# A change to a kernel

A Trainium2 kernel in raw Bass. Each change is traced through the code before it is run; then its result is given, and at the end why.

## The inputs

From the reference program:

~~~python
kernel_name = 'mk_seq_preln_d1_jaxref_r8_da4def'
_drawn_inputs = setup_inputs
def setup_inputs(seed: int=0):
    np.random.seed(seed)
    _w = jnp.asarray
    def _L0_attn_setup():
        import jax, jax.numpy as jnp
        import numpy as np
        DIM = 128
        DIM_HEAD = 64
        HEADS = DIM // DIM_HEAD
        WINDOW = 32
        EPS = 1e-05
        def _rotate_half(x):
            x1, x2 = jnp.split(x, 2, axis=-1)
            return jnp.concatenate((-x2, x1), axis=-1)
        key = jax.random.key(seed)
        k0, k1, k2 = jax.random.split(key, 3)
        B, T = (2, 256)
        x = jax.random.normal(k0, (B, T, DIM), dtype=jnp.float32)
        ln_w = jnp.ones((DIM,), dtype=jnp.float32)
        ln_b = jnp.zeros((DIM,), dtype=jnp.float32)
        w_qkv = jax.random.normal(k1, (3 * DIM, DIM), dtype=jnp.float32) * (1.0 / np.sqrt(DIM))
        w_out = jax.random.normal(k2, (DIM, DIM), dtype=jnp.float32) * (1.0 / np.sqrt(DIM))
        return {'x': x, 'ln_w': ln_w, 'ln_b': ln_b, 'w_qkv': w_qkv, 'w_out': w_out}
    _L0_attn_in = _L0_attn_setup()
    def _L0_ffn_setup():
        import jax, jax.numpy as jnp
        import numpy as np
        E, H, I, K = (8, 128, 256, 2)
        B, S = (4, 256)
        key = jax.random.key(seed)
        k1, k2, k3, k4 = jax.random.split(key, 4)
        x = jax.random.normal(k1, (B, S, H), dtype=jnp.float32)
        router_w = jax.random.uniform(k2, (E, H), dtype=jnp.float32, minval=-1.0, maxval=1.0) / np.sqrt(H).astype(np.float32)
        w13 = jax.random.normal(k3, (E, H, 2 * I), dtype=jnp.float32) * 0.02
        w2 = jax.random.normal(k4, (E, I, H), dtype=jnp.float32) * 0.02
        return {'x': x, 'router_w': router_w, 'w13': w13, 'w2': w2}
    _L0_ffn_in = _L0_ffn_setup()
    _d = {'L0_attn_x': _L0_attn_in['x'], 'L0_attn_ln_w': _L0_attn_in['ln_w'], 'L0_attn_ln_b': _L0_attn_in['ln_b'], 'L0_attn_w_qkv': _L0_attn_in['w_qkv'], 'L0_attn_w_out': _L0_attn_in['w_out'], 'L0_ffn_router_w': _L0_ffn_in['router_w'], 'L0_ffn_w13': _L0_ffn_in['w13'], 'L0_ffn_w2': _L0_ffn_in['w2']}
    _x0 = _d['L0_attn_x']
    _d['L0_attn_x'] = jax.random.normal(jax.random.fold_in(jax.random.key(seed), 1), (4, 1024, 128), dtype=_x0.dtype)
    del _x0
    return _d
def setup_inputs(seed=0):
    import zlib
    import numpy as np
    out = dict(_drawn_inputs(seed))
    spreads = {'L0_attn_ln_w': (1.0, 0.2), 'L0_attn_ln_b': (0.0, 0.1)}
    factors = {'L0_ffn_router_w': 8.0, 'L0_ffn_w13': 8.0, 'L0_ffn_w2': 8.0}
    for name, (base, spread) in spreads.items():
        noise = np.random.default_rng([zlib.crc32(name.encode()), seed]).standard_normal(out[name].shape)
        drawn = base * np.exp(spread * noise) if base else spread * noise
        out[name] = jnp.asarray(drawn.astype(out[name].dtype))
    for name, factor in factors.items():
        out[name] = (out[name] * factor).astype(out[name].dtype)
    return out
~~~

## The kernel

This version passes the check below.

~~~python
import numpy as np
import concourse.bass as bass
from concourse import mybir
from contextlib import ExitStack
BATCH, SEQ, DIM = 4, 1024, 128
HEADS, HEAD, BLOCK = 2, 64, 32
EXPERTS, HIDDEN = 8, 256
P = 128
HALF = 512
TPH = HALF // P
TPB = SEQ // P
HALVES = BATCH * SEQ // HALF
TOKENS = BATCH * SEQ
REGION = TOKENS + P
MOE_TILES = 2 * TOKENS // P + EXPERTS - 1
ROW = DIM + 2
NOWHERE = 4 * TOKENS
WEIGHTS, CONSTS = 8 * 16, 5 * 16
EPS = 1e-5
MASKED = -1e30
def program(nc, x, ln_w, ln_b, w_qk_t, w_rot_t, w_v_in, w_out_t, router_t, w13, w2, cos, sin, ident_in,
            small_in, row_in, squares_in, out):
    F32, F32R, BF16, I32 = mybir.dt.float32, mybir.dt.float32r, mybir.dt.bfloat16, mybir.dt.int32
    ACT, ALU, AX = mybir.ActivationFunctionType, mybir.AluOpType, mybir.AxisListType
    E = EXPERTS
    expert_rows = nc.dram_tensor("expert_rows", [E * REGION + P, ROW], F32).ap()
    results = nc.dram_tensor("results", [2 * TOKENS, DIM], F32).ap()
    ctx = ExitStack()
    with ctx:
        def sb(name, shape, dt=F32):
            return ctx.enter_context(nc.sbuf_tensor(name, shape, dt))
        def sem(name):
            return ctx.enter_context(nc.semaphore(name))
        ident = sb("ident", [P, P])
        squares = sb("squares", [P, 4 * P])
        squares_bf = sb("squares_bf", [P, 4, P], BF16)
        ident_bf = squares_bf[:, 0, :]
        before_bf = squares_bf[:, 1, :]
        ones_bf = squares_bf[:, 2, :]
        mask_bf = squares_bf[:, 3, :].rearrange("p (a c) -> p a c", a=2)
        small = sb("small", [P, 2 * E])
        rows = sb("rows", [1, E * E + MOE_TILES * E + MOE_TILES])
        lnw = sb("lnw", [P, 1])
        lnb = sb("lnb", [P, 1])
        w_qk = sb("w_qk", [P, 2 * DIM])
        w_v = sb("w_v", [P, DIM])
        w_vo = sb("w_vo", [P, HEADS, DIM])
        w_rot = sb("w_rot", [P, 2 * DIM])
        w_o = sb("w_o", [P, DIM])
        w_r = sb("w_r", [P, E])
        w13_split = sb("w13_split", [P, E, 2, 2 * HIDDEN], F32R)
        w2_sb = sb("w2_sb", [P, E, 2, DIM])
        cos_sb = sb("cos_sb", [P, SEQ])
        sin_sb = sb("sin_sb", [P, SEQ])
        pad_rows = sb("pad_rows", [P, ROW])
        minus_half = sb("minus_half", [P, TPB])
        x_t = sb("x_t", [P, TPB, DIM])
        stat1 = sb("stat1", [P, TPB, 6])
        mv1 = sb("mv1", [P, TPB, 2])
        co = sb("co", [P, 9, TPB])
        var12, r12, m_r12, y_bias, var1, r1, m_r1, s_scale, s_bias = (co[:, n, :] for n in range(9))
        y_n = sb("y_n", [P, TPB, DIM])
        s_t = sb("s_t", [P, TPB, DIM])
        xn_t = sb("xn_t", [P, BLOCK + SEQ])
        q_t = sb("q_t", [P, SEQ])
        k_t = sb("k_t", [P, BLOCK + SEQ])
        rope = sb("rope", [P, 4, HALF])
        vo = sb("vo", [P, 2, TPH, HEADS, DIM])
        prob = sb("prob", [P, HEADS * TPH, 64])
        prob_t = sb("prob_t", [P, HEADS * TPH, 2, P])
        smax = sb("smax", [P, HEADS * TPH])
        ssum = sb("ssum", [P, HEADS * TPH])
        srec = sb("srec", [P, HEADS * TPH])
        x2 = sb("x2", [P, 2, TPH, DIM])
        x2_all = sb("x2_all", [P, TOKENS // P, DIM])
        stat2 = sb("stat2", [P, TPH, 6])
        mv2 = sb("mv2", [P, TPH, 2])
        ve2 = sb("ve2", [P, TPH])
        r2 = sb("r2", [P, TPH])
        rowbuf = sb("rowbuf", [P, 2, 2, TPH, ROW])
        x3_t = sb("x3_t", [P, HALF])
        slots = sb("slots", [P, 2, 2, TPH], I32)
        lg = sb("lg", [P, TPH, E])
        ex = sb("ex", [P, TPH, E])
        t8 = [sb(f"t8_{n}", [P, TPH, E]) for n in range(8)]
        t1 = [sb(f"t1_{n}", [P, TPH]) for n in range(10)]
        base = sb("base", [P, E])
        slot_f = sb("slot_f", [P, 2, TPH])
        chosen = sb("chosen", [P, TPH, E], BF16)
        run = sb("run", [P, E])
        tb = [sb(f"tb_{n}", [1, E]) for n in range(5)]
        tb_i = sb("tb_i", [1, 2, E], I32)
        tbe = sb("tbe", [1, E, E])
        tbj = [sb(f"tbj_{n}", [1, MOE_TILES, E]) for n in range(2)]
        tj = [sb(f"tj_{n}", [1, MOE_TILES]) for n in range(3)]
        pad_at = sb("pad_at", [1, E], I32)
        tile_row = sb("tile_row", [1, MOE_TILES], I32)
        tile_exp = sb("tile_exp", [1, MOE_TILES], I32)
        XB = 8
        xg = sb("xg", [P, XB, ROW])
        xg_t = sb("xg_t", [P, 2, 2, P], F32R)
        gate = sb("gate", [P, 2, HIDDEN])
        hid = sb("hid", [P, 2, HIDDEN])
        hid_t = sb("hid_t", [P, 2, 2, P])
        y_sb = sb("y_sb", [P, XB, DIM])
        res = sb("res", [P, BATCH, TPB, 2, DIM])
        w13_sb = res[:].rearrange("p b t k d -> p (b t k d)")[:, 0:E * 2 * HIDDEN].rearrange("p (e n) -> p e n", e=E)
        ps = ctx.enter_context(nc.psum_tensor("ps", [P, 8, 512], F32))
        names = """waited x2_free weights consts w_loaded w_high w_split low_ready x_loaded x_used ln1_var y_coef ln1_coef yn_ready s_ready xT_mm xT_ev q_mm k_mm
            q_read k_read q_ready k_ready values_mm0 values_mm1 values_ev0 values_ev1 sc_mm sc_max sc_sub sc_exp sc_tr
            vo_mm ao_mm x2_ready ln2_var ln2_coef x3_ready x3_copied place_ready x3T_mm x3T_ev lg_mm lg_sub
            lg_exp chosen_ready pos_mm slots_ready x2_stored0 x2_stored1 scattered
            row_2_ready pool_chain pads_known tables padded zeroed halo squares_ready
            g_mm g_silu h_ready hT_mm hT_ev y_mm y_ev
            gT_mm gT_ev
            half_summed summed out_stored  pads_ready""".split()
        S = {n: sem(n) for n in names}
        x2_stored = [S["x2_stored0"], S["x2_stored1"]]
        values_mm = [S["values_mm0"], S["values_mm1"]]
        values_ev = [S["values_ev0"], S["values_ev1"]]
        xg_loaded = [sem(f"xg_loaded{n}") for n in range(XB)]
        y_stored = [sem(f"y_stored{n}") for n in range(XB)]
        res_loaded = [sem(f"res_loaded{b}") for b in range(BATCH)]
        def wait_apart(eng, semaphore, value):
            eng.wait_ge(semaphore, value)
            eng.sem_inc(S["waited"], 1)
        class Chain:
            def __init__(self, eng, name, length):
                self.eng, self.n = eng, length
                self.sems = [sem(f"{name}{k}") for k in range(length)]
            def turn(self, count):
                assert self.n == len(self.sems), (self.n, len(self.sems))
                self.count, self.n = count, 0
            def did(self, ins):
                ins.then_inc(self.sems[self.n], 1)
            def due(self, apart=False):
                (wait_apart if apart else type(self.eng).wait_ge)(self.eng, self.sems[self.n], self.count)
                self.n += 1
            def link(self, ins, apart=False):
                self.did(ins)
                self.due(apart)
        def kept(eng, count):
            return count if isinstance(count, int) else eng.snap(count)
        def read_table(eng, table, start, count, largest):
            _, values = nc.values_load_multi_w_load_instructions(
                table[0:1, bass.ds(start, count)], engines=[eng.engine], min_val=0, max_val=largest,
                skip_runtime_bounds_check_because="the table's entries are clamped when it is made")
            return values
        def run_halves(eng, front, step):
            def two(i, first, last):
                c1, c2 = kept(eng, i + 1), kept(eng, i + 2)
                step(i, 0, None if first else kept(eng, i), c1, c2)
                step(i + 1, 1, c1, c2, None if last else kept(eng, i + 3))
            front(0, 0, 1)
            two(0, True, False)
            with eng.Fori(1, BATCH - 1) as c:
                two(c * 2, False, False)
            two(HALVES - 2, False, True)
        def last_pair(i):
            return isinstance(i, int) and i >= HALVES - 2
        x_h = x.rearrange("b (t p) d -> b p t d", p=P)
        res_h = results.rearrange("(b t p k) d -> b p t k d", t=TPB, p=P, k=2)
        out_h = out.rearrange("b (t p) d -> b p t d", p=P)
        block = ctx.enter_context(nc.Block())
        @block.sync
        def _(sp):
            sp.dma_start(x_t[:], x_h[0]).then_inc(S["x_loaded"], 16)
            for dst, src in ((ident, ident_in), (w_v, w_v_in), (w_o, w_out_t), (lnw, ln_w), (lnb, ln_b),
                             (w_qk, w_qk_t), (w_rot, w_rot_t), (w_r, router_t)):
                sp.dma_start(dst[:], src).then_inc(S["weights"], 16)
            for dst, src in ((cos_sb, cos), (sin_sb, sin), (squares, squares_in), (small, small_in), (rows, row_in)):
                sp.dma_start(dst[:], src).then_inc(S["consts"], 16)
            sp.dma_start(w13_sb, w13.rearrange("e p n -> p e n")).then_inc(S["w_loaded"], 16)
            sp.dma_start(w2_sb[:], w2.rearrange("e (c p) n -> p e c n", p=P)).then_inc(S["w_loaded"], 16)
            def store_x2(i, h, n):
                sp.wait_ge(S["x2_ready"], n)
                sp.dma_start(x2_all[:, bass.ds(i * TPH, TPH), :], x2[:, h]).then_inc(x2_stored[h], 16)
                sp.wait_ge(x2_stored[h], i // 2 * 16 + 16)
                sp.sem_inc(S["x2_free"], 1)
            def step(i, h, n0, n, n1):
                if h == 0 and not last_pair(i):
                    sp.wait_ge(S["x_used"], (i // 2 + 1) * 2)
                    sp.dma_start(x_t[:], x_h[bass.ds(i // 2 + 1, 1)].rearrange("b p t d -> p (b t) d"))\
                        .then_inc(S["x_loaded"], 16)
                store_x2(i, h, n)
            run_halves(sp, lambda i, h, n: None, step)
            sp.wait_ge(S["pads_known"], 1)
            sp.wait_ge(S["pads_ready"], 3)
            for at in read_table(sp, pad_at, 0, E, (E - 1) * REGION + TOKENS):
                sp.dma_start(expert_rows[bass.ds(at, P), :], pad_rows[:]).then_inc(S["padded"], 16)
            sp.dma_start(expert_rows[E * REGION:E * REGION + P, :], pad_rows[:]).then_inc(S["padded"], 16)
            sp.wait_ge(S["tables"], 1)
            first_rows = read_table(sp, tile_row, 0, XB, E * REGION)
            sp.wait_ge(S["scattered"], HALVES * 2 * TPH * 16)
            sp.wait_ge(S["padded"], 16 * (E + 1))
            def load_rows(at, n):
                sp.dma_start(xg[:, n, :], expert_rows[bass.ds(at, P), :]).then_inc(xg_loaded[n], 16)
            for n, at in enumerate(first_rows):
                load_rows(at, n)
            with sp.Fori(1, MOE_TILES // XB) as m:
                for n, at in enumerate(read_table(sp, tile_row, m * XB, XB, E * REGION)):
                    sp.wait_ge(y_stored[n], m * 16)
                    load_rows(at, n)
            full = MOE_TILES // XB
            for n, at in enumerate(read_table(sp, tile_row, full * XB, MOE_TILES - full * XB, E * REGION)):
                sp.wait_ge(y_stored[n], full * 16)
                load_rows(at, n)
            for n in range(XB):
                sp.wait_ge(y_stored[n], 16 * len(range(n, MOE_TILES, XB)))
            for b in range(BATCH):
                sp.dma_start(res[:, b], res_h[b]).then_inc(res_loaded[b], 16)
            for b in range(BATCH):
                for part in range(2):
                    sp.wait_ge(S["summed"], 2 * b + part + 1)
                    t = slice(part * TPH, (part + 1) * TPH)
                    sp.dma_start(out_h[b][:, t, :], x2_all[:, b * TPB + part * TPH:b * TPB + (part + 1) * TPH, :])\
                        .then_inc(S["out_stored"], 16)
            sp.wait_ge(S["out_stored"], 16 * 2 * BATCH)
        @block.gpsimd
        def _(pool):
            pool.memset(minus_half[:], -0.5).then_inc(S["pool_chain"], 1)
            pool.memset(prob_t[:], 0.0).then_inc(S["zeroed"], 1)
            pool.memset(run[:], 0.0).then_inc(S["zeroed"], 1)
            for k in range(2):
                for h in range(2):
                    pool.iota(rowbuf[:, h, k, :, DIM:DIM + 1].bitcast(I32), pattern=[[2 * P, TPH], [0, 1]],
                              base=2 * (h * HALF) + k - 2 * SEQ, channel_multiplier=2).then_inc(S["pool_chain"], 1)
            pool.wait_ge(S["pool_chain"], 5)
            pool.memset(pad_rows[:, 0:DIM], 0.0).then_inc(S["pads_ready"], 1)
            pool.memset(pad_rows[:, DIM + 1:ROW], 0.0).then_inc(S["pads_ready"], 1)
            pool.iota(pad_rows[:, DIM:DIM + 1].bitcast(I32), pattern=[[0, 1]], base=NOWHERE,
                      channel_multiplier=0).then_inc(S["pads_ready"], 1)
            ln1 = Chain(pool, "roots1_link", 7)
            ln2 = Chain(pool, "roots2_link", 1)
            def roots1(n_b):
                ln1.turn(n_b)
                var, mean = mv1[:, :, 1], mv1[:, :, 0]
                wait_apart(pool, S["ln1_var"], n_b)
                ln1.did(pool.tensor_scalar(var12, var, 1.0 + EPS, EPS * EPS, ALU.mult, ALU.add))
                ln1.due(apart=True)
                ln1.link(pool.tensor_tensor(r12, var12, minus_half[:], ALU.pow), apart=True)
                ln1.link(pool.tensor_tensor(m_r12, mean, r12, ALU.mult), apart=True)
                pool.tensor_scalar(y_bias, m_r12, -1.0, None, ALU.mult).then_inc(S["y_coef"], 1)
                ln1.link(pool.tensor_scalar(var1, var, EPS, None, ALU.add), apart=True)
                ln1.link(pool.tensor_tensor(r1, var1, minus_half[:], ALU.pow), apart=True)
                ln1.link(pool.tensor_tensor(m_r1, mean, r1, ALU.mult), apart=True)
                ln1.link(pool.tensor_scalar(s_scale, r1, 1.0, None, ALU.add), apart=True)
                pool.tensor_scalar(s_bias, m_r1, -1.0, None, ALU.mult).then_inc(S["ln1_coef"], 1)
            def rotate_q(h, n):
                wait_apart(pool, S["q_read"], n)
                pool.tensor_tensor(q_t[:, h * HALF:(h + 1) * HALF], rope[:, 0, :], rope[:, 1, :],
                                   ALU.add).then_inc(S["q_ready"], 1)
            def step(i, h, n0, n, n1):
                ln2.turn(n)
                wait_apart(pool, S["ln2_var"], n)
                ln2.link(pool.tensor_scalar(ve2[:], mv2[:, :, 1], EPS, None, ALU.add), apart=True)
                pool.tensor_tensor(r2[:], ve2[:], minus_half[:, 0:TPH], ALU.pow).then_inc(S["ln2_coef"], 1)
                if n1 is not None:
                    rotate_q(1 - h, n1)
                if h == 0 and not last_pair(i):
                    roots1(kept(pool, i // 2 + 2))
                if n0 is not None:
                    dispatch(1 - h, n0)
                place = rowbuf[:, h, :, :, DIM:DIM + 1].bitcast(I32).rearrange("p k t o -> p (k t) o")
                pool.tensor_scalar(place, place, 2.0 * SEQ, None, ALU.add).then_inc(S["place_ready"], 1)
                if n0 is not None:
                    wait_apart(pool, S["scattered"], 2 * TPH * 16 * i)
            def dispatch(h, n):
                wait_apart(pool, S["place_ready"], n)
                wait_apart(pool, S["x3_ready"], n)
                wait_apart(pool, S["x3_copied"], n)
                wait_apart(pool, S["slots_ready"], n)
                for k in range(2):
                    for t in range(TPH):
                        pool.indirect_dma_start(
                            expert_rows[:, :], bass.IndirectOffsetOnAxis(ap=slots[:, h, k, t:t + 1], axis=0),
                            rowbuf[:, h, k, t, :], None).then_inc(S["scattered"], 16)
            roots1(1)
            run_halves(pool, lambda i, h, n: rotate_q(h, n), step)
            dispatch(1, HALVES)
            def store(n):
                pool.indirect_dma_start(
                    results[:, :], bass.IndirectOffsetOnAxis(ap=xg[:, n, DIM:DIM + 1].bitcast(I32), axis=0),
                    y_sb[:, n, :], None, bounds_check=2 * TOKENS - 1, oob_is_err=False).then_inc(y_stored[n], 16)
            with pool.Fori(0, MOE_TILES // XB) as m:
                for n in range(XB):
                    wait_apart(pool, S["y_ev"], m * XB + n + 1)
                    store(n)
            for j in range(MOE_TILES // XB * XB, MOE_TILES):
                pool.wait_ge(S["y_ev"], j + 1)
                store(j % XB)
        @block.tensor
        def _(pe):
            mm, tr = pe.matmul, pe.transpose
            def transpose_x(h, n):
                pe.wait_ge(S["yn_ready"], n)
                for t in range(TPH):
                    last = tr(ps[:, 0, t * P:(t + 1) * P], y_n[:, h * TPH + t, :], ident[:])
                last.then_inc(S["xT_mm"], 1)
            def project(h, c, done):
                xt = xn_t[:, BLOCK + h * HALF:BLOCK + (h + 1) * HALF]
                mm(ps[:, 2 + 2 * c, :], w_qk[:, c * DIM:(c + 1) * DIM], xt, start=True, stop=True)
                mm(ps[:, 3 + 2 * c, :], w_rot[:, c * DIM:(c + 1) * DIM], xt, start=True, stop=True).then_inc(done, 1)
            def project_v(h, s, n):
                pe.wait_ge(S["k_read" if s else "q_read"], n)
                for t in range(TPH):
                    at = (BLOCK if s == 0 else 0) + h * HALF + t * P
                    last = mm(ps[:, 2 + 2 * s + t // 2, t % 2 * 2 * DIM:(t % 2 + 1) * 2 * DIM],
                              xn_t[:, at:at + P], w_vo[:].rearrange("p a d -> p (a d)"), start=True, stop=True)
                last.then_inc(values_mm[s], 1)
            def scores(i, h, n):
                pe.wait_ge(S["q_ready"], n)
                pe.wait_ge(S["k_ready"], n)
                for a in range(HEADS):
                    first = 1 if h == 0 else 0
                    if first:
                        mm(ps[:, a, 0:64], ident_bf, mask_bf[:, 0, :], start=True, stop=True)
                    mm(ps[:, a, 64 * first:64 * TPH], ident_bf,
                       mask_bf[:, 1:2, :].to_broadcast([P, TPH - first, 64]), start=not first, stop=True,
                       skip_group_check=True)
                for t in range(TPH):
                    for g in range(P // BLOCK):
                        at = h * HALF + t * P + g * BLOCK
                        for a in range(HEADS):
                            last = mm(ps[g * BLOCK:(g + 1) * BLOCK, a, t * 64:(t + 1) * 64],
                                      q_t[a * HEAD:(a + 1) * HEAD, at:at + BLOCK],
                                      k_t[a * HEAD:(a + 1) * HEAD, at:at + 2 * BLOCK],
                                      start=False, stop=True, skip_group_check=True)
                last.then_inc(S["sc_mm"], 1)
            def values(i, h, n):
                pe.wait_ge(S["sc_tr"], n)
                for t in range(TPH):
                    for a in range(HEADS):
                        for s in range(2):
                            last = mm(ps[:, 1, t * P:(t + 1) * P], prob_t[:, a * TPH + t, 1 - s, :],
                                      vo[:, s, t, a, :], start=(a == 0 and s == 0), stop=(a == 1 and s == 1))
                last.then_inc(S["ao_mm"], 1)
            def transpose_x3(h, n):
                pe.wait_ge(S["x3_ready"], n)
                for t in range(TPH):
                    last = tr(ps[:, 6, t * P:(t + 1) * P], rowbuf[:, h, 0, t, 0:DIM], ident[:])
                last.then_inc(S["x3T_mm"], 1)
            def logits(n):
                pe.wait_ge(S["x3T_ev"], n)
                for t in range(TPH):
                    last = mm(ps[:, 7, t * E:(t + 1) * E], x3_t[:, t * P:(t + 1) * P], w_r[:], start=True, stop=True)
                last.then_inc(S["lg_mm"], 1)
            def positions(n):
                pe.wait_ge(S["chosen_ready"], n)
                mm(ps[:, 7, 64:64 + TPH * E], before_bf, chosen[:].rearrange("p t e -> p (t e)"),
                   start=True, stop=True, skip_group_check=True)
                for t in range(TPH - 1):
                    later = TPH - 1 - t
                    mm(ps[:, 7, 64 + (t + 1) * E:64 + TPH * E], ones_bf,
                       chosen[:, t:t + 1, :].to_broadcast([P, later, E]), start=False, stop=True,
                       skip_group_check=True)
                for t in range(TPH):
                    last = mm(ps[:, 7, 64 + TPH * E:64 + (TPH + 1) * E], ones_bf, chosen[:, t, :],
                              start=False, stop=True, skip_group_check=True)
                last.then_inc(S["pos_mm"], 1)
            def front(i, h, n):
                transpose_x(h, n)
                pe.wait_ge(S["xT_ev"], n)
                project(h, 0, S["q_mm"])
                project(h, 1, S["k_mm"])
                project_v(h, 0, n)
                pe.wait_ge(S["squares_ready"], 1)
                scores(i, h, n)
                project_v(h, 1, n)
            def step(i, h, n0, n, n1):
                if n1 is not None:
                    transpose_x(1 - h, n1)
                pe.wait_ge(values_ev[1], n)
                values(i, h, n)
                if n1 is not None:
                    pe.wait_ge(S["xT_ev"], n1)
                    project(1 - h, 0, S["q_mm"])
                    project(1 - h, 1, S["k_mm"])
                if n0 is not None:
                    positions(n0)
                if n1 is not None:
                    project_v(1 - h, 0, n1)
                    scores(i + 1, 1 - h, n1)
                transpose_x3(h, n)
                logits(n)
                if n1 is not None:
                    project_v(1 - h, 1, n1)
            pe.wait_ge(S["weights"], WEIGHTS)
            for a in range(HEADS):
                d = slice(a * HEAD, (a + 1) * HEAD)
                last = mm(ps[:, 4 + a, 0:DIM], w_v[d, :], w_o[d, :], start=True, stop=True)
            last.then_inc(S["vo_mm"], 1)
            pe.wait_ge(S["halo"], 3)
            pe.wait_ge(S["zeroed"], 2)
            run_halves(pe, front, step)
            positions(HALVES)
            def rows_t(j, n, p):
                pe.wait_ge(xg_loaded[n], (j // XB + 1) * 16)
                tr(ps[:, 2 + p, 0:P], xg[:, n, 0:DIM], ident[:]).then_inc(S["gT_mm"], 1)
            def hidden(j, p, e):
                pe.wait_ge(S["low_ready"], j + 1)
                mm(ps[:, p, :], xg_t[:, p, 0, :], w13_split[:, bass.ds(e, 1), 1, :], start=True, stop=False)
                mm(ps[:, p, :], xg_t[:, p, 0, :], w13_split[:, bass.ds(e, 1), 0, :], start=False, stop=False)
                mm(ps[:, p, :], xg_t[:, p, 1, :], w13_split[:, bass.ds(e, 1), 0, :], start=False, stop=True)\
                    .then_inc(S["g_mm"], 1)
            def hidden_t(j, p):
                pe.wait_ge(S["h_ready"], j + 1)
                for c in range(2):
                    last = tr(ps[:, 4 + p, c * P:(c + 1) * P], hid[:, p, c * P:(c + 1) * P], ident[:])
                last.then_inc(S["hT_mm"], 1)
            def result(j, p, e):
                pe.wait_ge(S["hT_ev"], j + 1)
                for c in range(2):
                    last = mm(ps[:, 6 + p, 0:DIM], hid_t[:, p, c, :], w2_sb[:, bass.ds(e, 1), c, :],
                              start=(c == 0), stop=(c == 1))
                last.then_inc(S["y_mm"], 1)
            pe.wait_ge(S["w_loaded"], 32)
            pe.wait_ge(S["w_split"], 1)
            pe.wait_ge(S["tables"], 1)
            first = 2 + XB
            e = read_table(pe, tile_exp, 0, first, E - 1)
            rows_t(0, 0, 0)
            rows_t(1, 1, 1)
            hidden(0, 0, e[0])
            rows_t(2, 2, 0)
            hidden(1, 1, e[1])
            hidden_t(0, 0)
            def tile_turn(j, n, p, loaded, e, e_result):
                if loaded is not None:
                    pe.wait_ge(xg_loaded[n], loaded * 16)
                    tr(ps[:, 3 - p, 0:P], xg[:, n, 0:DIM], ident[:]).then_inc(S["gT_mm"], 1)
                hidden(j, p, e)
                hidden_t(j - 1, 1 - p)
                result(j - 2, p, e_result)
            for j in range(2, first):
                tile_turn(j, (j + 1) % XB, j % 2, (j + 1) // XB + 1, e[j], e[j - 2])
            full = (MOE_TILES - first) // XB
            with pe.Fori(0, full) as m:
                e = read_table(pe, tile_exp, m * XB + first - 2, XB + 2, E - 1)
                for n in range(XB):
                    tile_turn(m * XB + first + n, (first + n + 1) % XB, n % 2, m + (first + n + 1) // XB + 1,
                              e[n + 2], e[n])
            rest = first + full * XB
            e = read_table(pe, tile_exp, rest - 2, MOE_TILES - rest + 2, E - 1)
            for j in range(rest, MOE_TILES):
                tile_turn(j, (j + 1) % XB, j % 2, (j + 1) // XB + 1 if j + 1 < MOE_TILES else None,
                          e[j - rest + 2], e[j - rest])
            j = MOE_TILES
            hidden_t(j - 1, (j - 1) % 2)
            result(j - 2, j % 2, e[j - rest])
            result(j - 1, (j - 1) % 2, e[j - rest + 1])
        @block.scalar
        def _(act):
            ac = act.activation
            def normalise(i, h, n):
                act.wait_ge(S["y_coef"], kept(act, i // 2 + 1))
                for t in range(h * TPH, (h + 1) * TPH):
                    last = ac(y_n[:, t, :], x_t[:, t, :], ACT.Identity, bias=y_bias[:, t:t + 1], scale=r12[:, t:t + 1])
                last.then_inc(S["yn_ready"], 1)
                if h == 1:
                    act.wait_ge(S["yn_ready"], n)
                    act.sem_inc(S["x_used"], 1)
            def front_x(i, h, n):
                act.wait_ge(S["xT_mm"], n)
                ac(xn_t[:, BLOCK + h * HALF:BLOCK + (h + 1) * HALF], ps[:, 0, :], ACT.Identity,
                   bias=lnb[:, 0:1], scale=lnw[:, 0:1]).then_inc(S["xT_ev"], 1)
            def take_values(s, n):
                act.wait_ge(values_mm[s], n)
                ac(vo[:, s].rearrange("p t a d -> p (t a d)"), ps[:, 2 + 2 * s:4 + 2 * s, :].rearrange("p b n -> p (b n)"),
                   ACT.Copy).then_inc(values_ev[s], 1)
            def x3_ev(h, n):
                act.wait_ge(S["x3T_mm"], n)
                ac(x3_t[:], ps[:, 6, :], ACT.Copy).then_inc(S["x3T_ev"], 1)
            def copy_x3(h, n):
                act.wait_ge(S["x3_ready"], n)
                ac(rowbuf[:, h, 1, :, 0:DIM], rowbuf[:, h, 0, :, 0:DIM], ACT.Copy).then_inc(S["x3_copied"], 1)
            def residual(i, h):
                act.wait_ge(S["ln1_coef"], kept(act, i // 2 + 1))
                for t in range(h * TPH, (h + 1) * TPH):
                    last = ac(s_t[:, t, :], x_t[:, t, :], ACT.Identity, bias=s_bias[:, t:t + 1],
                              scale=s_scale[:, t:t + 1])
                last.then_inc(S["s_ready"], 1)
                if h == 1:
                    act.wait_ge(S["s_ready"], i + 1)
                    act.sem_inc(S["x_used"], 1)
            def router_exp(n):
                act.wait_ge(S["lg_sub"], n)
                ac(ex[:], lg[:], ACT.Exp).then_inc(S["lg_exp"], 1)
            def front(i, h, n):
                normalise(i, h, n)
                front_x(i, h, n)
                act.wait_ge(S["consts"], CONSTS)
                ac(squares_bf[:].rearrange("p a c -> p (a c)"), squares[:], ACT.Copy).then_inc(S["squares_ready"], 1)
                residual(i, 0)
                residual(i + 1, 1)
                take_values(0, n)
            def step(i, h, n0, n, n1):
                act.wait_ge(S["sc_sub"], n)
                ac(prob[:], prob[:], ACT.Exp, scale=float(HEAD) ** -0.5).then_inc(S["sc_exp"], 1)
                if n0 is not None:
                    router_exp(n0)
                if n1 is not None:
                    normalise(i + 1, 1 - h, n1)
                take_values(1, n)
                if n0 is not None:
                    copy_x3(1 - h, n0)
                if n1 is not None:
                    front_x(i + 1, 1 - h, n1)
                if h == 1 and n1 is not None:
                    residual(i + 1, 0)
                    act.wait_ge(S["x2_ready"], n)
                    residual(i + 2, 1)
                if n1 is not None:
                    take_values(0, n1)
                x3_ev(h, n)
            act.wait_ge(S["weights"], WEIGHTS)
            act.wait_ge(S["vo_mm"], 1)
            ac(w_vo[:], ps[:, 4:6, 0:DIM], ACT.Copy).then_inc(S["halo"], 1)
            run_halves(act, front, step)
            copy_x3(1, HALVES)
            router_exp(HALVES)
            act.wait_ge(S["w_loaded"], 32)
            ac(w13_split[:, :, 0, :], w13_sb, ACT.Copy).then_inc(S["w_high"], 1)
            def silu(j, p):
                act.wait_ge(S["g_mm"], j + 1)
                ac(gate[:, p, :], ps[:, p, 0:HIDDEN], ACT.Silu).then_inc(S["g_silu"], 1)
            def rows_ev(j, p):
                act.wait_ge(S["gT_mm"], j + 1)
                ac(xg_t[:, p, 0, :], ps[:, 2 + p, 0:P], ACT.Copy).then_inc(S["gT_ev"], 1)
            rows_ev(0, 0)
            rows_ev(1, 1)
            silu(0, 0)
            with act.Fori(0, (MOE_TILES - 3) // 2) as m:
                for n in range(2):
                    j = m * 2 + 2 + n
                    rows_ev(j, n)
                    silu(j - 1, 1 - n)
            for j in range(2 + (MOE_TILES - 3) // 2 * 2, MOE_TILES):
                rows_ev(j, j % 2)
                silu(j - 1, (j - 1) % 2)
            silu(MOE_TILES - 1, (MOE_TILES - 1) % 2)
        @block.vector
        def _(dve):
            tt, ts, red = dve.tensor_tensor, dve.tensor_scalar, dve.tensor_reduce
            ln1 = Chain(dve, "stats_link", 1)
            ln2 = Chain(dve, "ln2_link", 1)
            first_pick = Chain(dve, "first_pick_link", 7)
            second_pick = Chain(dve, "second_pick_link", 5)
            weigh = Chain(dve, "weight_link", 6)
            place = Chain(dve, "place_link", 6)
            sc = Chain(dve, "score_link", 4)
            def stats(n_b):
                ln1.turn(n_b)
                dve.wait_ge(S["x_loaded"], n_b * 16)
                for t in range(TPB):
                    last = dve.bn_stats(stat1[:, t, :], x_t[:, t, :])
                ln1.link(last, apart=True)
                for t in range(TPB):
                    last = dve.bn_aggr(mv1[:, t, :], stat1[:, t, :])
                last.then_inc(S["ln1_var"], 1)
            def rotate_parts(h, n, c, made, read):
                at = slice(h * HALF, (h + 1) * HALF)
                dve.wait_ge(made, n)
                tt(rope[:, 2 * c, :], ps[:, 2 + 2 * c, :], cos_sb[:, at], ALU.mult)
                tt(rope[:, 2 * c + 1, :], ps[:, 3 + 2 * c, :], sin_sb[:, at], ALU.mult).then_inc(read, 1)
            def rotate_k(h, n):
                dve.wait_ge(S["k_read"], n)
                tt(k_t[:, BLOCK + h * HALF:BLOCK + (h + 1) * HALF], rope[:, 2, :], rope[:, 3, :],
                   ALU.add).then_inc(S["k_ready"], 1)
            def softmax_a(i, h, n):
                sc.turn(n)
                s = ps[:, 0:2, 0:TPH * 64].rearrange("p a (t k) -> p a t k", k=64)
                dve.wait_ge(S["sc_mm"], n)
                sc.link(red(smax[:], s, AX.X, ALU.max))
                tt(prob[:].rearrange("p (a t) k -> p a t k", a=HEADS), s,
                   smax[:].rearrange("p (a t) -> p a t", a=HEADS).unsqueeze(3).to_broadcast([P, HEADS, TPH, 64]),
                   ALU.subtract).then_inc(S["sc_sub"], 1)
            def softmax_b(n0, n):
                dve.wait_ge(S["sc_exp"], n)
                sc.did(red(ssum[:], prob[:], AX.X, ALU.add))
                if n0 is not None:
                    route_start(n0)
                sc.due()
                sc.link(dve.reciprocal(srec[:], ssum[:]))
                sc.link(tt(prob[:], prob[:], srec[:].unsqueeze(2).to_broadcast([P, HEADS * TPH, 64]), ALU.mult),
                        apart=True)
                for g in range(P // BLOCK):
                    q = slice(g * BLOCK, (g + 1) * BLOCK)
                    last = dve.transpose(prob_t[q, :, :, q].rearrange("p n s q -> p (n s) q"),
                                         prob[q].rearrange("p n (s k) -> p (n s) k", k=BLOCK))
                last.then_inc(S["sc_tr"], 1)
            def sum_x2(i, h, n):
                dve.wait_ge(S["s_ready"], n)
                dve.wait_ge(S["ao_mm"], n)
                dve.wait_ge(S["x2_free"], n)
                tt(x2[:, h].rearrange("p t d -> p (t d)"), ps[:, 1, :],
                   s_t[:, h * TPH:(h + 1) * TPH, :].rearrange("p t d -> p (t d)"), ALU.add)\
                    .then_inc(S["x2_ready"], 1)
                dve.wait_ge(S["x2_ready"], n)
                for t in range(TPH):
                    last = dve.bn_stats(stat2[:, t, :], x2[:, h, t, :])
                ln2.turn(n)
                ln2.link(last, apart=True)
                for t in range(TPH):
                    last = dve.bn_aggr(mv2[:, t, :], stat2[:, t, :])
                last.then_inc(S["ln2_var"], 1)
            def second_norm(i, h, n):
                dve.wait_ge(S["ln2_coef"], n)
                for t in range(TPH):
                    last = ts(rowbuf[:, h, 0, t, 0:DIM], x2[:, h, t, :], mv2[:, t, 0:1], r2[:, t:t + 1],
                              ALU.subtract, ALU.mult)
                last.then_inc(S["x3_ready"], 1)
            per_e = lambda a: a.unsqueeze(2).to_broadcast([P, TPH, E])
            rank = small[:, 0:E].unsqueeze(1).to_broadcast([P, TPH, E])
            top_p, second_p = t1[1], t1[3]
            first, second, masked = t8[2], t8[5], t8[6]
            total, total_eps, kept_sum, kept_rec = t1[5:9]
            row_of, row_1, row_2 = t8[0], t8[1], t8[3]
            def route_start(n):
                first_pick.turn(n)
                logit = ps[:, 7, 0:TPH * E].rearrange("p (t e) -> p t e", e=E)
                dve.wait_ge(S["lg_mm"], n)
                first_pick.link(red(t1[0][:], logit, AX.X, ALU.max))
                tt(lg[:], logit, per_e(t1[0][:]), ALU.subtract).then_inc(S["lg_sub"], 1)
            def route_first(n):
                same, key, top = t8[0], t8[1], t1[2]
                weigh.turn(n)
                dve.wait_ge(S["lg_exp"], n)
                first_pick.did(red(top_p[:], ex[:], AX.X, ALU.max))
                weigh.did(red(total[:], ex[:], AX.X, ALU.add))
                first_pick.due()
                first_pick.did(tt(same[:], ex[:], per_e(top_p[:]), ALU.is_equal))
                weigh.due()
                weigh.did(dve.scalar_tensor_tensor(out=total_eps[:], in0=total[:], scalar=1e-6, in1=top_p[:],
                                                   op0=ALU.mult, op1=ALU.add))
                first_pick.due()
                first_pick.link(tt(key[:], same[:], rank, ALU.mult))
                first_pick.link(red(top[:], key[:], AX.X, ALU.max))
                first_pick.link(tt(first[:], key[:], per_e(top[:]), ALU.is_equal))
                first_pick.link(dve.scalar_tensor_tensor(out=masked[:], in0=first[:], scalar=-4.0, in1=ex[:],
                                                         op0=ALU.mult, op1=ALU.add))
            def route_second(h, n):
                same, key, top = t8[3], t8[4], t1[4]
                second_pick.turn(n)
                second_pick.link(red(second_p[:], masked[:], AX.X, ALU.max))
                second_pick.did(tt(same[:], masked[:], per_e(second_p[:]), ALU.is_equal))
                weigh.due()
                weigh.did(tt(kept_sum[:], total_eps[:], second_p[:], ALU.add))
                second_pick.due()
                second_pick.did(tt(key[:], same[:], rank, ALU.mult))
                weigh.due()
                weigh.did(dve.reciprocal(kept_rec[:], kept_sum[:]))
                second_pick.due()
                second_pick.did(red(top[:], key[:], AX.X, ALU.max))
                weigh.due()
                weigh.did(tt(rowbuf[:, h, 0, :, DIM + 1], top_p[:], kept_rec[:], ALU.mult))
                second_pick.due()
                second_pick.did(tt(second[:], key[:], per_e(top[:]), ALU.is_equal))
                weigh.due()
                weigh.did(tt(rowbuf[:, h, 1, :, DIM + 1], second_p[:], kept_rec[:], ALU.mult))
                second_pick.due()
                tt(chosen[:], first[:], second[:], ALU.add).then_inc(S["chosen_ready"], 1)
                weigh.due()
            counts = ps[:, 7, 64:64 + (TPH + 1) * E].rearrange("p (t e) -> p t e", e=E)
            def places_1(n):
                place.turn(n)
                place.did(tt(base[:], run[:], small[:, E:2 * E], ALU.add))
            def places_2(n):
                dve.wait_ge(S["pos_mm"], n)
                place.due()
                place.did(tt(row_of[:], counts[:, 0:TPH, :], base[:].unsqueeze(1).to_broadcast([P, TPH, E]), ALU.add))
            def places_3(n):
                place.due()
                place.did(tt(row_1[:], row_of[:], first[:], ALU.mult))
                tt(row_2[:], row_of[:], second[:], ALU.mult).then_inc(S["row_2_ready"], 1)
            def places_4(n):
                place.due()
                place.did(red(slot_f[:, 0, :], row_1[:], AX.X, ALU.add))
                dve.wait_ge(S["row_2_ready"], n)
                place.due()
                place.did(red(slot_f[:, 1, :], row_2[:], AX.X, ALU.add))
            def places_5(h, n):
                place.due()
                place.did(tt(run[:], counts[:, TPH, :], run[:], ALU.add))
                dve.tensor_copy(slots[:, h], slot_f[:]).then_inc(S["slots_ready"], 1)
                place.due()
            def step(i, h, n0, n, n1):
                softmax_a(i, h, n)
                softmax_b(n0, n)
                if n0 is not None:
                    route_first(n0)
                    route_second(1 - h, n0)
                if h == 0 and not last_pair(i):
                    stats(kept(dve, i // 2 + 2))
                sum_x2(i, h, n)
                if n1 is not None:
                    rotate_parts(1 - h, n1, 0, S["q_mm"], S["q_read"])
                    rotate_parts(1 - h, n1, 1, S["k_mm"], S["k_read"])
                    rotate_k(1 - h, n1)
                if n0 is not None:
                    places_1(n0)
                    places_2(n0)
                    places_3(n0)
                    places_4(n0)
                    places_5(1 - h, n0)
                second_norm(i, h, n)
            def front(i, h, n):
                dve.wait_ge(S["consts"], CONSTS)
                rotate_parts(h, n, 0, S["q_mm"], S["q_read"])
                rotate_parts(h, n, 1, S["k_mm"], S["k_read"])
                rotate_k(h, n)
            dve.sem_inc(S["x2_free"], 2)
            dve.memset(xn_t[:, 0:BLOCK], 0.0).then_inc(S["halo"], 1)
            dve.memset(k_t[:, 0:BLOCK], 0.0).then_inc(S["halo"], 1)
            stats(1)
            dve.wait_ge(S["zeroed"], 2)
            run_halves(dve, front, step)
            route_start(HALVES)
            route_first(HALVES)
            route_second(1, HALVES)
            places_1(HALVES)
            places_2(HALVES)
            places_3(HALVES)
            places_4(HALVES)
            places_5(1, HALVES)
            ct = Chain(dve, "table_link", 12)
            ct.turn(1)
            lk = ct.link
            le = rows[0:1, 0:E * E].rearrange("o (e f) -> o e f", f=E)
            jj = rows[0:1, E * E:E * E + MOE_TILES * E].rearrange("o (j e) -> o j e", e=E)
            j128 = rows[0:1, E * E + MOE_TILES * E:]
            lk(tt(tb[0][:], run[0:1, :], small[0:1, E:2 * E], ALU.add))
            dve.tensor_copy(pad_at[:], tb[0][:]).then_inc(S["pads_known"], 1)
            lk(ts(tb_i[:, 0, :], run[0:1, :], float(P - 1), None, ALU.add))
            lk(ts(tb_i[:, 1, :], tb_i[:, 0, :], 7, None, ALU.arith_shift_right))
            lk(dve.tensor_copy(tb[1][:], tb_i[:, 1, :]))
            lk(tt(tbe[:], le, tb[1][:].unsqueeze(1).to_broadcast([1, E, E]), ALU.mult))
            lk(red(tb[2][:], tbe[:], AX.X, ALU.add))
            lk(ts(tb[3][:], tb[1][:], -float(P), float(REGION), ALU.mult, ALU.add))
            lk(tt(tbj[0][:], tb[2][:].unsqueeze(1).to_broadcast([1, MOE_TILES, E]), jj, ALU.is_le))
            lk(tt(tbj[1][:], tbj[0][:], tb[3][:].unsqueeze(1).to_broadcast([1, MOE_TILES, E]), ALU.mult))
            lk(red(tj[0][:], tbj[1][:], AX.X, ALU.add))
            lk(tt(tj[1][:], tj[0][:], j128, ALU.add))
            dve.tensor_scalar(tile_row[:], tj[1][:], float(E * REGION), None, ALU.min)
            lk(red(tj[2][:], tbj[0][:], AX.X, ALU.add))
            dve.tensor_scalar(tile_exp[:], tj[2][:], float(E - 1), None, ALU.min).then_inc(S["tables"], 1)
            dve.wait_ge(S["w_high"], 1)
            tt(w13_split[:, :, 1, :], w13_sb, w13_split[:, :, 0, :].bitcast(F32), ALU.subtract)\
                .then_inc(S["w_split"], 1)
            def rows_low(j, p):
                dve.wait_ge(S["gT_ev"], j + 1)
                tt(xg_t[:, p, 1, :], ps[:, 2 + p, 0:P], xg_t[:, p, 0, :].bitcast(F32), ALU.subtract)\
                    .then_inc(S["low_ready"], 1)
            def gated(j, p):
                dve.wait_ge(S["g_silu"], j + 1)
                tt(hid[:, p, :], ps[:, p, HIDDEN:2 * HIDDEN], gate[:, p, :], ALU.mult).then_inc(S["h_ready"], 1)
            def hidden_ev(j, p):
                dve.wait_ge(S["hT_mm"], j + 1)
                dve.tensor_copy(hid_t[:, p].rearrange("p c q -> p (c q)"), ps[:, 4 + p, 0:2 * P])\
                    .then_inc(S["hT_ev"], 1)
            def result_ev(j, p, n, turn):
                dve.wait_ge(S["y_mm"], j + 1)
                if not isinstance(j, int) or j >= XB:
                    dve.wait_ge(y_stored[n], turn * 16)
                ts(y_sb[:, n, :], ps[:, 6 + p, 0:DIM], xg[:, n, DIM + 1:ROW], None, ALU.mult).then_inc(S["y_ev"], 1)
            def turn(j):
                if j + 1 < MOE_TILES:
                    rows_low(j + 1, (j + 1) % 2)
                if j >= 1:
                    hidden_ev(j - 1, (j - 1) % 2)
                gated(j, j % 2)
                if j >= 2:
                    result_ev(j - 2, j % 2, (j - 2) % XB, (j - 2) // XB)
            first = 2 + XB
            rows_low(0, 0)
            for j in range(first):
                turn(j)
            full = (MOE_TILES - first) // XB
            with dve.Fori(0, full) as m:
                for n in range(XB):
                    j = m * XB + first + n
                    rows_low(j + 1, 1 - n % 2)
                    hidden_ev(j - 1, 1 - n % 2)
                    gated(j, n % 2)
                    result_ev(j - 2, n % 2, n, m + 1)
            for j in range(first + full * XB, MOE_TILES):
                turn(j)
            j = MOE_TILES
            hidden_ev(j - 1, (j - 1) % 2)
            result_ev(j - 2, j % 2, (j - 2) % XB, (j - 2) // XB)
            result_ev(j - 1, (j - 1) % 2, (j - 1) % XB, (j - 1) // XB)
            dve.wait_ge(x2_stored[0], 16 * (HALVES // 2))
            dve.wait_ge(x2_stored[1], 16 * (HALVES // 2))
            for b in range(BATCH):
                dve.wait_ge(res_loaded[b], 16)
                for part in range(2):
                    tile = x2_all[:, b * TPB + part * TPH:b * TPB + (part + 1) * TPH, :]
                    t = slice(part * TPH, (part + 1) * TPH)
                    tt(tile, tile, res[:, b, t, 0, :], ALU.add).then_inc(S["half_summed"], 1)
                    dve.wait_ge(S["half_summed"], 2 * b + part + 1)
                    tt(tile, tile, res[:, b, t, 1, :], ALU.add).then_inc(S["summed"], 1)
def _tables():
    inv = (1.0 / np.float32(10000.0) ** (np.arange(0, HEAD, 2, dtype=np.float32) / np.float32(HEAD))).astype(np.float32)
    angle = (np.arange(SEQ, dtype=np.float32)[None, :] * inv[:, None]).astype(np.float32)
    cos = np.tile(np.cos(angle), (4, 1)).astype(np.float32)
    sin = np.sin(angle).astype(np.float32)
    sin = np.tile(np.concatenate([-sin, sin]), (2, 1)).astype(np.float32)
    k, m = np.arange(P)[:, None], np.arange(P)[None, :]
    q, key = np.arange(P)[:, None], np.arange(64)[None, :] - BLOCK
    dist = q % BLOCK - key
    seen = (dist >= 0) & (dist < BLOCK)
    start = seen & ((q >= BLOCK) | (key >= 0))
    mask = np.concatenate([np.where(s, 0.0, MASKED) for s in (start, seen)], axis=1)
    squares = np.concatenate([k == m, k < m, np.ones((P, P)), mask], axis=1).astype(np.float32)
    e = np.arange(EXPERTS)
    small = np.tile(np.concatenate([EXPERTS - e, e * REGION]).astype(np.float32), (P, 1))
    j = np.arange(MOE_TILES)
    row = np.concatenate([(e[None, :] <= e[:, None]).ravel(), np.repeat(j, EXPERTS), j * P]).astype(np.float32)
    return {"cos": cos, "sin": sin, "ident": (k == m).astype(np.float32), "small": small,
            "row": row[None, :], "squares": squares}
def kernel(L0_attn_x, L0_attn_ln_w, L0_attn_ln_b, L0_attn_w_qkv, L0_attn_w_out, L0_ffn_router_w,
           L0_ffn_w13, L0_ffn_w2):
    import concourse.bacc as bacc
    from concourse.bass_utils import run_bass_kernel_spmd
    qkv_t = np.asarray(L0_attn_w_qkv).T
    swap = np.arange(2 * DIM).reshape(-1, 2, HEAD // 2)[:, ::-1].ravel()
    arrays = {
        "x": L0_attn_x, "ln_w": np.asarray(L0_attn_ln_w)[:, None], "ln_b": np.asarray(L0_attn_ln_b)[:, None],
        "w_qk_t": qkv_t[:, :2 * DIM], "w_rot_t": qkv_t[:, swap], "w_v": np.asarray(L0_attn_w_qkv)[2 * DIM:],
        "w_out_t": np.asarray(L0_attn_w_out).T,
        "router_t": np.asarray(L0_ffn_router_w).T, "w13": L0_ffn_w13, "w2": L0_ffn_w2, **_tables(),
    }
    arrays = {n: np.ascontiguousarray(a) for n, a in arrays.items()}
    nc = bacc.Bacc("TRN2", target_bir_lowering=False, num_devices=1)
    args = [nc.dram_tensor(f"in_{n}", a.shape, mybir.dt.from_np(a.dtype), kind="ExternalInput").ap()
            for n, a in arrays.items()]
    args.append(nc.dram_tensor("out", (BATCH, SEQ, DIM), mybir.dt.float32, kind="ExternalOutput").ap())
    program(nc, *args)
    r = run_bass_kernel_spmd(nc, [{f"in_{n}": a for n, a in arrays.items()}], core_ids=[0])
    return r.results[0]["out"]
~~~

## The check

Each version is built for the chip and then run in the instruction-level simulator with its race detector on. The run must end, and the outputs must be finite and agree with the reference within bounds. A version can fail by a data race, a semaphore race, a deadlock, NaN or inf, wrong values, a read of memory that it has not written, or a refusal by the build. The simulator fills memory that was never written with NaN and refuses most reads of bytes that still belong to an earlier tile.

## Change 1, to the kernel above

~~~diff
--- before.py
+++ after.py
@@ -96,7 +96,7 @@
         pad_at = sb("pad_at", [1, E], I32)
         tile_row = sb("tile_row", [1, MOE_TILES], I32)
         tile_exp = sb("tile_exp", [1, MOE_TILES], I32)
-        XB = 8
+        XB = 9
         xg = sb("xg", [P, XB, ROW])
         xg_t = sb("xg_t", [P, 2, 2, P], F32R)
         gate = sb("gate", [P, 2, HIDDEN])
~~~

### Trace

1. The diff has one hunk: `XB = 8` becomes `XB = 9`. It reshapes `xg` to [128, 9, 130] and `y_sb` to [128, 9, 128], adds one semaphore each to `xg_loaded` and `y_stored`, and changes the `read_table` counts, `first = 2 + XB` and every loop over `XB` in the sp, pool, PE and DVE programs. The ACT tile loop does not use `XB`.

2. Space. `xg` grows by 520 bytes and `y_sb` by 512 per partition. The large buffers (`w13_split` 32768, `res` 32768, `x2_all` 16384 and the rest) come to about 200760 bytes before the change, so about 201792 after. Against the roughly 208 KiB (212992) of the Trainium skill's SBUF page, about 11 KiB remain. Two more semaphores stay below the 256 on the core, of which some are reserved. The register file's size is not printed.

3. Do the row loads still match the slots? `MOE_TILES` is 2*4096/128 + 7 = 71. sp loads tiles 0..8, then `Fori(1, 7)` loads m = 1..6, tiles 9..62, then 71 - 63 = 8 tiles, 63..70. Tile 9m+n goes to slot n after `y_stored[n]` reaches 16m. Pool stores 7*9 tiles, then 63..70 with `j % XB`. These counts agree.

4. PE slots. `first` = 11, `full` = 60//9 = 6, `rest` = 65. In the loop j = 9m+11+n, and tile j+1 = 9m+12+n has slot `(first + n + 1) % XB` = (n+12)%9 and load number m+(n+12)//9+1. At m=0, n=0 that is tile 12, slot 3, load 2, which is correct. The `e[n + 2]` and `e[n]` offsets start at 9m+9 = j-2-n, also correct.

5. Does the parity still follow the tile? The PE loop passes `n % 2` as p. Before the change j = 8m+10+n, so p equals j%2. Now j = 9m+11+n, whose parity is (m+1+n)%2. At m=0, n=0: j = 11, true parity 1, passed p = 0. At m=1, n=0: j = 20, passed 0, correct. At m=5, n=8: j = 64, passed 0, correct. Parity is reversed on even m, and DVE's `1 - n % 2` and `n % 2` reverse in the same iterations. ACT takes `m * 2 + 2 + n`, so its p is always the true parity.

6. The first boundary by hand. The static PE turn j=10 has p=0, so it transposes tile 11 with `tr(ps[:, 3 - p, 0:P]` into bank 3. ACT's `rows_ev(11, 1)` reads bank 3, and DVE's static `turn(10)` runs `rows_low(11, 1)`, also reading bank 3. The next PE turn, j=11 with p=0, writes tile 12 into bank 3 again, where bank 2 would be the alternate.

7. Is that second write ordered after the two reads? Between the two transposes PE runs `hidden(10)` (`low_ready` >= 11, tile 10's low part), `hidden_t(9)` (`h_ready` >= 10) and `result(8)` (`hT_ev` >= 9). Then tile 12 waits only on `xg_loaded[3]` >= 32, which depends on tile 3's store. DVE's `rows_low(11)` comes after `gated(9)` on its queue, and ACT's `rows_ev(11)` after `silu(9)`; the waits reach no later than those. `low_ready` >= 12 is awaited only in `hidden(11)`, after the transpose. Nothing orders the write behind either read. The Trainium skill's PSUM page says a TensorE write and a ScalarE or VectorE access in one bank and quadrant at once collide without arbitration.

8. Further consequences. `rows_ev(12, 0)` reads bank 2, holding tile 10, while tile 12 sits in bank 3. `hidden(11, 0, e)` reads `xg_t[:, 0]`, tile 10's rows, which `rows_ev(12, 0)` may overwrite meanwhile. It writes bank 0 while ACT's `silu(11, 1)` reads bank 1. Values would therefore be wrong too.

9. Could a hang come first? Every `then_inc` and wait still counts one per tile, and the index totals are unchanged, so the counts give no cycle.

10. Weighing: the setup and the first eleven turns keep the two-bank alternation. At tile 12 PE reuses bank 3 with no wait behind the readers of tile 11, on every schedule an unordered pair. The wrong values follow from the same parity split but show only at the end. The forecast is a data race in PSUM.

Verdict before the run: it fails with a data race (chance of passing: 2 in 100).

### Result

The version failed with a data race.

~~~text
PsumBankConflict: PSUM bank conflict (core 0): PE WRITE(ps) and the earlier DVE READ(ps) both use PSUM bank 3, partitions 0-31, and nothing orders them: the earlier instruction is DVE instruction #561 and engine PE is only synchronized with DVE instructions through #559.
Prior Instruction I-3588 : DVE TensorTensor wait:S[gT_ev]>=12 out=[dt.float32r@xg_t_set+384:[[512, 128], [1, 128]]] in=[dt.float32@ps_set+1536:[[4096, 128], [1, 128]], dt.float32@xg_t_set+256:[[512, 128], [1, 128]]] op=AluOpType.subtract  update:S[low_ready]++1
Current Instruction I-1951 :  PE Matmult wait:S[xg_loaded3]>=R[PE_tmp_1948] out=[dt.float32@ps_set+1536:[[4096, 128], [1, 128]]] in=[dt.float32@ident_set:[[128, 128], [1, 128]], dt.float32@xg_set+390:[[1170, 128], [1, 128]]] start_tensor_calc=True stop_tensor_calc=True is_transpose=True tile_size=(128, 128) tile_position=(0, 0)  update:S[gT_mm]++1
~~~

## Trying a fix

Step 5 found this fault, and steps 6 and 7 the pair reported: PE's transpose of tile 12, waiting on `xg_loaded3`, writes bank 3 while DVE #561, tile 11's `rows_low` (`gT_ev` >= 12), reads it; PE knows DVE only through #559. The static `n % 2` in both loops needs an even body of 2 * XB turns.

~~~diff
--- before.py
+++ after.py
@@ -435,11 +435,13 @@
             for j in range(2, first):
                 tile_turn(j, (j + 1) % XB, j % 2, (j + 1) // XB + 1, e[j], e[j - 2])
-            full = (MOE_TILES - first) // XB
+            full = (MOE_TILES - first) // (2 * XB)
             with pe.Fori(0, full) as m:
-                e = read_table(pe, tile_exp, m * XB + first - 2, XB + 2, E - 1)
-                for n in range(XB):
-                    tile_turn(m * XB + first + n, (first + n + 1) % XB, n % 2, m + (first + n + 1) // XB + 1,
-                              e[n + 2], e[n])
-            rest = first + full * XB
+                for k in range(2):
+                    start = first + k * XB
+                    e = read_table(pe, tile_exp, m * (2 * XB) + start - 2, XB + 2, E - 1)
+                    for n in range(XB):
+                        tile_turn(m * (2 * XB) + start + n, (start + n + 1) % XB, (start + n) % 2,
+                                  m * 2 + (start + n + 1) // XB + 1, e[n + 2], e[n])
+            rest = first + full * 2 * XB
             e = read_table(pe, tile_exp, rest - 2, MOE_TILES - rest + 2, E - 1)
             for j in range(rest, MOE_TILES):
@@ -776,13 +778,14 @@
             for j in range(first):
                 turn(j)
-            full = (MOE_TILES - first) // XB
+            full = (MOE_TILES - first) // (2 * XB)
             with dve.Fori(0, full) as m:
-                for n in range(XB):
-                    j = m * XB + first + n
-                    rows_low(j + 1, 1 - n % 2)
-                    hidden_ev(j - 1, 1 - n % 2)
-                    gated(j, n % 2)
-                    result_ev(j - 2, n % 2, n, m + 1)
-            for j in range(first + full * XB, MOE_TILES):
+                for n in range(2 * XB):
+                    j = m * (2 * XB) + first + n
+                    p = (first + n) % 2
+                    rows_low(j + 1, 1 - p)
+                    hidden_ev(j - 1, 1 - p)
+                    gated(j, p)
+                    result_ev(j - 2, p, n % XB, m * 2 + n // XB + 1)
+            for j in range(first + full * 2 * XB, MOE_TILES):
                 turn(j)
             j = MOE_TILES
~~~

With 18 turns per body, j = 18m + 11 + n, so `(first + n) % 2` is the true parity for every m, as on ACT. Three bodies cover tiles 11 to 64, and the static tail still starts at 65. Slots, load numbers and store counts agree at both halves. PE reads its table twice per body, eleven entries each time, so the main doubt is register use and expression lowering in the longer body. The space total is unchanged by the patch. A pass is likely. Chance of passing: 88 in 100.

The patched version passed the check.

The run confirms that longer loop bodies build and pass with the ring of nine kept; the patched version was not run on a chip. The patch cures the fault, adds no wait and gives up no part of the change, only a shorter loop body. "needs an even body of 2 * XB turns" is too strong: static turns for tiles 11 to 64, like those of the tail, would also give the true parity.

## Why change 1 failed

A two-way buffer index taken from the inner counter alone follows the tile number on every trip only if the body's length is even; that is arithmetic on the code's own lines. At `XB = 8`, tile j+1 reused the bank of tile j-1, whose ACT and DVE readers the previous turn's wait on `low_ready` had covered. The no-order finding is the message's. By the Trainium skill's PSUM page a chip would be harmed on overlap, and without overlap the mismatched banks still give wrong data (not run).

The trace in hindsight. The forecast was right. Steps 5 to 7 decided it, and they hold. The ACT read of the same bank, named in step 7, is likewise unordered by the code but is not in the message. Step 2 left the register file open; reaching the simulator settles that this version built. The wrong values of step 8 were not run to an output. The patched version has neither fault, since its PE, DVE and ACT parities agree on every trip.

To carry over. When a loop's unroll count changes, as it does here with the ring size, check whether the loop body derives a two-way buffer index from the inner counter. Compare its parity with the tile number across two outer trips, and with each engine that computes it differently.
